# A change to a kernel

A Trainium2 kernel in raw Bass. Each change is traced through the code before it is run; then its result is given, and at the end why.

## The inputs

The reference program's inputs, by name, type and shape:

~~~text
x: float32 [1, 512, 512]
ctx_1024: float32 [1, 8192, 512]
itok_BxS_0_4095: int32 [1, 512]
itok_BxS2_1_4095: int32 [1, 8192]
L0_xattn_W_q: float32 [512, 512]
L0_xattn_b_q: float32 [512]
L0_xattn_W_kv: float32 [512, 1024]
L0_xattn_b_kv: float32 [1024]
L0_xattn_W_o: float32 [512, 512]
L0_xattn_b_o: float32 [512]
L0_attn_w_qkv: float32 [512, 1536]
L0_attn_w_o: float32 [512, 512]
L0_attn_log_scale: float32 [16]
L0_ffn_router_w: float32 [32, 512]
L0_ffn_router_bias: float32 [32]
L0_ffn_gate_w: float32 [32, 128, 512]
L0_ffn_up_w: float32 [32, 128, 512]
L0_ffn_down_w: float32 [32, 512, 128]
L0_ffn_sgate_w: float32 [512, 512]
L0_ffn_sup_w: float32 [512, 512]
L0_ffn_sdown_w: float32 [512, 512]
~~~

## The kernel

This version passes the check below. Parts that the changes do not touch are left out, as marked.

~~~python
import math
from contextlib import ExitStack
import concourse.bass as bass
from concourse import mybir
F32 = mybir.dt.float32
F32R = mybir.dt.float32r
I32 = mybir.dt.int32
ALU = mybir.AluOpType
ACT = mybir.ActivationFunctionType
AX = mybir.AxisListType.X
T = 512
D = 512
NKEY = 8192
NCH = 16
NE = 36
SCALE = 1.0 / math.sqrt(32.0)
EPS = 1e-5
MAGIC = 12582912.0
INV2PI = 0.15915494309189535
P2A = 6.28125
P2B = 0.0019350051879882812
P2C = 3.019915981956753e-07
HALF_PI = 1.5707963267948966
NEG = -1.0e30
class Engine:
    def __init__(self, e, sem):
        self.e, self.sem, self.n, self.seen = e, sem, 0, {}
    def wait(self, *marks):
        for m in marks:
            if m is None:
                continue
            if isinstance(m, list):
                self.wait(*m)
                continue
            sem, value = m
            if self.seen.get(id(sem), 0) < value:
                self.e.wait_ge(sem, value)
                self.seen[id(sem)] = value
    def sig(self, ins):
        self.n += 1
        ins.then_inc(self.sem, 1)
        return (self.sem, self.n)
    def last(self):
        return (self.sem, self.n) if self.n else None
class Lane:
    def __init__(self, sem):
        self.sem, self.n = sem, 0
    def dma(self, q, out, in_):
        out, in_ = (a.bitcast(F32) if a.dtype == F32R else a for a in (out, in_))
        q.e.dma_start(out, in_).then_inc(self.sem, 16)
        self.n += 16
        return (self.sem, self.n)
def build(nc, A, out):
    top = ExitStack()
    with top:
        def sem(name):
            return top.enter_context(nc.semaphore(name))
        PE = Engine(nc.tensor, sem("pe_done"))
        DV = Engine(nc.vector, sem("dve_done"))
        AC = Engine(nc.scalar, sem("act_done"))
        PL = Engine(nc.gpsimd, sem("pool_done"))
        SP = Engine(nc.sync, sem("sp_done"))
        lanes = []
        def lane(name):
            lanes.append(Lane(sem(name)))
            return lanes[-1]
        def stack():
            st = ExitStack()
            def sb(name, shape, dt=F32):
                return st.enter_context(nc.sbuf_tensor(name, shape, dt))
            return st, sb
        def barrier(but=()):
            marks = [x.last() for x in (PE, DV, AC, PL)] + [(l.sem, l.n) for l in lanes if l.n and l not in but]
            for x in (PE, DV, AC, PL, SP):
                x.wait(marks)
        def split(src, hi, lo, ready, free=None, lo_engine=None):
            AC.wait(ready, free)
            m = AC.sig(nc.scalar.copy(hi, src))
            x = lo_engine or DV
            x.wait(ready, free, m)
            return x.sig(x.e.tensor_tensor(lo, src, hi.bitcast(F32), ALU.subtract))
        def mm3(o, lh, ll, rh, rl, nk, first=True, last=True, between=None):
            for k in range(nk):
                for i, (a_, b_) in enumerate(((lh, rh), (lh, rl), (ll, rh))):
                    ins = nc.tensor.matmul(o, a_(k), b_(k), start=first and k + i == 0,
                                           stop=last and k == nk - 1 and i == 2)
                    if between and k + i < nk + 1:
                        between()
            return ins
        kscr = nc.dram_tensor("kscr", (4, NCH, 2, 128, 512), F32, kind="Internal").ap()
        vscr = nc.dram_tensor("vscr", (4, NCH, 128, 512), F32, kind="Internal").ap()
        cscr = nc.dram_tensor("cscr", (8, 2, 2, 16, 2, 512), F32, kind="Internal").ap()
        qscr = nc.dram_tensor("qscr", (4, 128, 4, 512), F32, kind="Internal").ap()
        wscr = nc.dram_tensor("wscr", (NE, 512), F32, kind="Internal").ap()
        PS = top.enter_context(nc.psum_tensor("PS", [128, 8, 512], F32))
        base, sbp = stack()
        ident = sbp("ident", [128, 128])
        cst = sbp("cst", [128, 48])
        ones = sbp("ones", [128, 32])
        X = sbp("X", [128, 4, 512])
        st6 = sbp("st6", [128, 4, 6])
        mv = sbp("mv", [128, 4, 2])
        rstd = sbp("rstd", [128, 4])
        epst = sbp("epst", [128, 1])
        hpi = sbp("hpi", [128, 1])
        l_c = lane("l_const")
        l_a = lane("l_a")
        l_b = lane("l_b")
        l_w = lane("l_w")
        t_const = l_c.dma(SP, ident[:, :], A["c_ident"])
        t_const = l_c.dma(SP, cst[:, :], A["cst"])
        t_ones = DV.sig(nc.vector.memset(ones[:, :], 1.0))
        DV.sig(nc.vector.memset(hpi[:, :], HALF_PI))
        t_eps = DV.sig(nc.vector.memset(epst[:, :], EPS))
        def warm(n, bank):
            for i in range(n):
                nc.tensor.matmul(PS[:, bank, 0:128], ident[:, :], ident[:, :], start=True, stop=True)
        def normalize(src, xn, t, ready):
            DV.wait(ready)
            m = DV.sig(nc.vector.bn_stats(st6[:, t, :], src[:, t, :]))
            DV.wait(m)
            m = DV.sig(nc.vector.bn_aggr(mv[:, t, :], st6[:, t, :]))
            AC.wait(m, t_eps)
            m = AC.sig(nc.scalar.activation(rstd[:, t:t + 1], mv[:, t, 1:2], ACT.Sqrt, bias=epst[:, 0:1]))
            DV.wait(m)
            m = DV.sig(nc.vector.reciprocal(rstd[:, t:t + 1], rstd[:, t:t + 1]))
            DV.wait(m)
            return DV.sig(nc.vector.tensor_scalar(xn[:, t, :], src[:, t, :], mv[:, t, 0:1], rstd[:, t:t + 1],
                                                  ALU.subtract, ALU.mult))
        def transpose_tile(xn, hT, lT, t, ready):
            PE.wait(ready, t_const)
            for c in range(4):
                ins = nc.tensor.transpose(PS[:, 4 + t, c * 128:(c + 1) * 128], xn[:, t, c * 128:(c + 1) * 128], ident[:, :])
            cols = slice(t * 128, (t + 1) * 128)
            return split(PS[:, 4 + t, :].rearrange("p (c n) -> p c n", c=4), hT[:, :, cols], lT[:, :, cols], PE.sig(ins))
        def transpose_split(blk, hT, lT, ready, free=None):
            PE.wait(ready, t_const, free)
            tr = []
            for c in range(4):
                for t in range(4):
                    ins = nc.tensor.transpose(PS[:, c, t * 128:(t + 1) * 128], blk(t, c), ident[:, :])
                tr.append(PE.sig(ins))
            done = []
            for c in range(4):
                done.append(split(PS[:, c, :], hT[:, c, :], lT[:, c, :], tr[c], free))
            return done
        cross, sbc = stack()
        nm = sbc("nm", [128, 16, 4])
        R = [sbc(f"R{i}", [128, 4, 512], F32R) for i in range(4)]
        cs2 = sbc("cs2", [128, 2, 4, 512])
        two, sbt = stack()
        Wh = sbt("Wh", [128, 4, 1024], F32R)
        Wl = sbt("Wl", [128, 4, 1024], F32R)
        khd = [sbt(f"khd{i}", [128, 4, 768], F32R) for i in range(2)]
        kh = [x_[:, :, 0:512] for x_ in khd]
        kl = sbt("kl", [128, 4, 512], F32R)
        qe = sbt("qe", [128, 4, 512])
        s1, sb1 = stack()
        mpart = sb1("mpart", [128, 16, 4, NCH])
        qh = sb1("qh", [128, 4, 512], F32R)
        ql = sb1("ql", [128, 4, 512], F32R)
        rel = [sb1(f"rel{i}", [128, 2, 2, 256]) for i in range(2)]
        l_q = lane("l_q")
        def write_parts(q, ln, parts, first=0):
            for i, p_ in enumerate(parts):
                m_ = ln.dma(q, qscr[first + i], p_[:, :, :])
            return m_
        def Qs(p_, ix, cols=slice(0, 512)):
            x_ = (Wh, Wl)[ix // 8]
            o_ = ix % 8 * 512
            return x_[p_, o_ // 1024, o_ % 1024 + cols.start:o_ % 1024 + cols.stop]
        s1b, sbx = stack()
        y = [sbx(f"y{i}", [128, 4, 512]) for i in range(1)]
        yh, yl = R[0:2], R[2:4]
        kr = [sbx(f"kr{i}", [128, 4, 512]) for i in range(2)]
        ks, vo = cs2[:, 0, :, :], [cs2[:, 1, :, :]]
        cs = [sbx(f"cs{i}", [128, 2, 512]) for i in range(2)]
        ang = sbx("ang", [128, 1536])
        nn = sbx("nn", [128, 1536])
        cosv = sbx("cosv", [128, 1536])
        sinv = sbx("sinv", [128, 1536])
        wq, wk, wv, xn, qsw = ks, vo[0], kr[1], qe, kr[1]
# ... lines 183 to 188 left out
        def load_input(c):
            return l_y.dma(SP, y[0][:, :, :], A["y"][c].rearrange("p (k n) -> p k n", k=4))
# ... lines 191 to 198 left out
        t_wv = l_wv.dma(SP, wv[:, :, :], wkv_[:, :, 512:1024])
        PE.wait(t_const)
        warm(40, 7)
        DV.wait(tp, t_const)
        m = DV.sig(nc.vector.tensor_copy(ang[:, :], posi))
        DV.wait(m)
# ... lines 205 to 210 left out
        for part in (P2A, P2B, P2C):
# ... lines 212 to 221 left out
        t_sin = AC.sig(nc.scalar.activation(sinv[:, :], ang[:, :], ACT.Sin))
        AC.wait(m, t_eps)
        AC.sig(nc.scalar.activation(cosv[:, :], cosv[:, :], ACT.Sin, scale=-1.0, bias=hpi[:, 0:1]))
        AC.wait(t_sin)
        t_cs = AC.sig(nc.scalar.mul(nn[:, 0:1024], sinv[:, 0:1024], -1.0))
        SP.wait(t_cs)
# ... lines 228 to 231 left out
        t_cscr = [(l.sem, l.n) for l in l_t]
# ... lines 233 to 248 left out
        def query_input():
            PE.wait(t_n)
            for t in range(4):
                for c in range(4):
                    ins = nc.tensor.transpose(PS[:, t, c * 128:(c + 1) * 128], xn[:, t, c * 128:(c + 1) * 128], ident[:, :])
                cols = slice(t * 128, (t + 1) * 128)
                t_q.append(split(PS[:, t, :].rearrange("p (c n) -> p c n", c=4), xh[:, :, cols], xl[:, :, cols], PE.sig(ins)))
        def project_queries():
            PE.wait(t_q, t_wqs)
            for g in range(4):
                o = PS[:, (4, 5, 0, 1)[g], :]
                ins = mm3(o, lambda k: wqh[:, k, g * 128:(g + 1) * 128], lambda k: wql[:, k, g * 128:(g + 1) * 128],
                          lambda k: xh[:, k, :], lambda k: xl[:, k, :], 4)
                m_ = PE.sig(ins)
                AC.wait(m_)
                ev.append(AC.sig(nc.scalar.activation(qe[:, g, :], o, ACT.Identity, bias=cst[:, 8 + g:9 + g])))
                if g == 0:
                    ev_sign.append(AC.sig(nc.scalar.activation(sinq, sinv[:, 1024:1536], ACT.Copy, scale=cst[:, 20:21])))
            return m_
        ev_sign, qrot, qhm = [], {}, {}
        def rotate_query(g):
            z, x_ = qsw[:, g, :], qe[:, g, :]
            DV.wait(ev[g], ev_sign, t_wvs)
            m_ = DV.sig(nc.vector.stream_shuffle(z, x_, halves))
            DV.wait(m_)
            a = DV.sig(nc.vector.tensor_tensor(x_, x_, cosq, ALU.mult))
            b_ = DV.sig(nc.vector.tensor_tensor(z, z, sinq, ALU.mult))
            DV.wait(a, b_)
            qrot[g] = DV.sig(nc.vector.tensor_tensor(x_, x_, z, ALU.add))
        def query_high(g):
            AC.wait(qrot[g])
            qhm[g] = AC.sig(nc.scalar.copy(qh[:, g, :], qe[:, g, :]))
        def query_low():
            DV.wait(qhm[3], qrot[3])
            t_ql = DV.sig(nc.vector.tensor_tensor(ql[:, :, :], qe[:, :, :], qh[:, :, :].bitcast(F32), ALU.subtract))
            SP.wait(qhm[3], t_ql)
            qout.append(write_parts(SP, l_q, (qh, ql)))
        qout = []
        l_cs = [lane(f"l_cs{i}") for i in range(2)]
        l_ko = lane("l_ko")
        l_lo = lane("l_lo")
        l_vo = lane("l_vo")
        yin, yhm, ylm, csm = {}, {}, {}, {}
        k_use, kh_out, kl_out, v_out, khm, khd_m, kl_m = {}, {}, {}, {}, {}, {}, {}
        kev, ropes = {}, {}
        halves = [(i + 16) % 32 for i in range(32)]
        maxfree, cycle, half = [None] * 3, [0], {}
        bank = [0, [None, None]]
        slot, events = [0], {}
        def at_slot(n, fn, *a_):
            events.setdefault(n, []).append((fn, a_))
        def tick():
            for fn, a_ in events.pop(slot[0], []):
                fn(*a_)
            slot[0] += 1
        def load_y(c):
            if c < NCH:
                SP.wait(yhm.get(c - 1), ylm.get(c - 1))
                yin[c] = load_input(c)
        def load_cs(c):
            if c < NCH:
                SP.wait(ropes.get((c - 2, 3)))
                for r in range(0, 128, 32):
                    csm[c] = l_cs[c % 2].dma(SP, cs[c % 2][r:r + 32, :, :],
                                             cscr[c // 2, c % 2].rearrange("s f t n -> (s f) t n"))
        def y_high(c, k):
            AC.wait(yin[c], k_use.get(c - 2))
            yhm[c] = AC.sig(nc.scalar.copy(yh[c % 2][:, k, :], y[0][:, k, :]))
        def y_low(c):
            PL.wait(yin[c], k_use.get(c - 2), yhm[c])
            ylm[c] = PL.sig(nc.gpsimd.tensor_tensor(yl[c % 2][:, :, :], y[0][:, :, :], yh[c % 2][:, :, :].bitcast(F32),
                                                    ALU.subtract))
            load_y(c + 1)
        def rope(c, g):
            x, z, ct = kr[c % 2][:, g, :], ks[:, g, :], cs[c % 2]
            DV.wait(kev[c][g], t_wqs, ropes.get((c - 1, g)))
            m = DV.sig(nc.vector.stream_shuffle(z, x, halves))
            E = PL if c else DV
# ... lines 327 to 330 left out
            ropes[c, g] = E.sig(E.e.tensor_tensor(x, x, z, ALU.add))
            E.wait(ropes[c, g], max_last.get(c - 2))
            khd_m[c, g] = E.sig(E.e.tensor_tensor(khd[c % 2][:, g, 512:768], x[:, 0:256], x[:, 256:512], ALU.subtract))
            if g == 3:
                load_cs(c + 2)
        def key_high(c, g):
            x_ = khd[c % 2]
            AC.wait(ropes[c, g], max_last.get(c - 2), kh_out.get(c - 2))
            khm[c, g] = AC.sig(nc.scalar.copy(x_[:, g, 0:512], kr[c % 2][:, g, :]))
        def key_low(c):
            PL.wait(khm[c, 3], kl_out.get(c - 1), k_use[-1])
            kl_m[c] = PL.sig(nc.gpsimd.tensor_tensor(kl[:, :, :], kr[c % 2][:, :, :], kh[c % 2][:, :, :].bitcast(F32),
                                                     ALU.subtract))
            SP.wait(khm[c, 3])
            kh_out[c] = l_ko.dma(SP, kscr[:, c, 0].rearrange("g p n -> p g n"), kh[c % 2][:, :, :])
            SP.wait(kl_m[c])
            kl_out[c] = l_lo.dma(SP, kscr[:, c, 1].rearrange("g p n -> p g n"), kl[:, :, :])
        def score_pairs(c, g, qp, which, left, right):
            for t in range(2):
                qt = 2 * qp + t
                for hd in range(4):
                    rows = slice(32 * hd, 32 * hd + 32)
                    keys = slice(256, 512) if hd // 2 == which else slice(512, 768)
                    o = PS[:, 2 * (left if hd // 2 == which else right) + hd % 2, t * 256:(t + 1) * 256]
                    ins = nc.tensor.matmul(o, qh[rows, g, qt * 128:(qt + 1) * 128], khd[c % 2][rows, g, keys],
                                           start=True, stop=True)
            return PE.sig(ins)
        def relu(i, b, m):
            AC.wait(m)
            return AC.sig(nc.scalar.activation(rel[i][:, :, :, :],
                                               PS[:, 2 * b:2 * b + 2, :].rearrange("p j (t n) -> p j t n", t=2), ACT.Relu))
        def larger(c, g, qp, hp, i, b, *marks):
            DV.wait(*marks)
            for j in range(2):
                for t in range(2):
                    m = DV.sig(nc.vector.tensor_tensor_reduce(
                        out=rel[i][:, j, t, :], in0=PS[:, 2 * b + j, t * 256:(t + 1) * 256], in1=rel[i][:, j, t, :],
                        scale=1.0, scalar=NEG, op0=ALU.add, op1=ALU.max,
                        accum_out=mpart[:, 4 * (2 * hp + j) + g, 2 * qp + t, c:c + 1]))
            return m
        def maxima_1(c, i):
            g, qp = i // 2, i % 2
            r = [(cycle[0] + j) % 3 for j in range(3)]
            PE.wait(qhm[g], khm[c, g], khd_m[c, g], maxfree[r[0]], maxfree[r[1]])
            m = score_pairs(c, g, qp, 0, r[0], r[1])
            half[c, i] = r, relu(0, r[1], m)
        def maxima_2(c, i):
            g, qp = i // 2, i % 2
            r, t_r = half.pop((c, i))
            cycle[0] += 1
            PE.wait(maxfree[r[2]], t_r)
            max_last[c] = m = score_pairs(c, g, qp, 1, r[1], r[2])
            maxfree[r[2]] = t_l = relu(1, r[2], m)
            maxfree[r[1]] = larger(c, g, qp, 1, 0, r[1], m, t_r)
            maxfree[r[0]] = larger(c, g, qp, 0, 1, r[0], t_l)
        max_last = {}
        kp = [kh[0], kl, kh[1]]
        vt = [qe[:, i, :].rearrange("p (j n) -> p j n", j=4) for i in range(3)]
        l_qs = lane("l_qs")
        l_k = [lane(f"l_k{i}") for i in range(3)]
        l_v = [lane(f"l_v{i}") for i in range(3)]
        NB = 4 * NCH
        kin, vin, qk_use, pv_use = {}, {}, {}, {}
        def load_k(n):
            if n >= NB:
                return
            g, c = n // NCH, n % NCH
            i = n % 3
            SP.wait(pv_use.get(n - 3), qk_use.get(n - 3))
            for row, part in ((0, 0), (32, 0), (64, 1)):
                kin[n] = l_k[i].dma(SP, kp[i][row:row + 32, :, :], kscr[g, c, part].rearrange("(h p) n -> p h n", h=4))
            vin[n] = l_v[i].dma(SP, vt[i], vscr[g, c].rearrange("p (j n) -> p j n", j=4))
        yin[1], yhm[0], ylm[0] = t_y1, t_y0s, t_y0s
        SP.wait(t_cscr[0])
        load_cs(0)
        SP.wait(t_cscr[1])
        load_cs(1)
        PE.wait(t_wks)
        def at(u, m, fn, *a_):
            at_slot(12 * u + m, fn, *a_)
        for g, u in enumerate((4, 5, 7, 9)):
            at(u, 0, rope, 0, g)
            at(u, 1, rotate_query, g)
            at(u + 1, 4, key_high, 0, g)
            at(u + 1, 8, query_high, g)
        at(12, 0, query_low)
        for c in range(NCH):
            if c + 1 < NCH:
                d = 0 if c else 4
                for k, (u, m) in enumerate(((0, 9), (1, 4), (1, 9), (2, 4))):
                    at(8 * c + u + d, m, y_high, c + 1, k)
                at(8 * c + 2 + d, 4, y_low, c + 1)
            for g in range(4):
                if c:
                    at(8 * c + g + 1, 10, rope, c, g)
                    at(8 * c + g + 5, 4, key_high, c, g)
            at(8 * c + (8 if c else 11), 5, key_low, c)
            for i in range(8):
                n = 8 * c + i
                m = max(12 * (6 + n), 12 * 10 + 11 * n)
                at_slot(m + 2, maxima_1, c, i)
                at_slot(m + 7, maxima_2, c, i)
        for c in range(NCH):
            kev[c] = []
            for u in range(8):
                if c == 0 and u == 3:
                    query_input()
                if c == 0 and u == 4:
# ... lines 439 to 443 left out
                bank[0] += 1
                PE.wait(yhm[c], ylm[c], bank[1][b])
                H, L = yh[c % 2], yl[c % 2]
                if u < 4:
# ... lines 448 to 458 left out
                if u < 4:
                    AC.wait(kl_m.get(c - 2), list(qrot.values()) if c == 1 else None)
                    m = AC.sig(nc.scalar.activation(kr[c % 2][:, u, :], PS[:, 6 + b, :], ACT.Identity,
                                                    bias=cst[:, 12 + u:13 + u]))
                    kev[c].append(m)
                else:
                    AC.wait(v_out.get(c - 1))
                    m = AC.sig(nc.scalar.copy(vo[0][:, :, (u - 4) * 128:(u - 3) * 128],
                                              PS[:, 6 + b, :].rearrange("p (g n) -> p g n", g=4)))
                bank[1][b] = m
                tick()
            SP.wait(m)
            v_out[c] = l_vo.dma(SP, vscr[:, c].rearrange("g p n -> p g n"), vo[0][:, :, :])
        while events:
            tick()
        SP.wait(k_use[NCH - 1], qout, kh_out[NCH - 1], kl_out[NCH - 1], v_out[NCH - 1], max_last[NCH - 2])
        for i, w_ in enumerate((0, 1, 0)):
            for j, x_ in enumerate((Wh, Wl)):
                t_qst = l_qs.dma(SP, x_[32 * i:32 * i + 32, :, :].rearrange("p a b -> p (a b)")
                                 .rearrange("p (h m) -> p h m", h=2),
                                 qscr[w_].rearrange("(j h p) g n -> p j h (g n)", j=2, h=2)[:, j])
        load_k(0)
        load_k(1)
        PL.wait(max_last[NCH - 2], kh_out[NCH - 2], kl_out[NCH - 1])
        for i in range(2):
            PL.sig(nc.gpsimd.memset(kp[i][96:97, :, :].bitcast(F32), 1.0))
        DV.wait(DV.last())
        t_nm = DV.sig(nc.vector.tensor_reduce(nm[:, :, :], mpart[:, :, :, :], AX, ALU.max, negate=True))
        barrier([l_qs] + l_k + l_v)
        s1b.close()
        s1.close()
        s2, sb2 = stack()
        nmT = sb2("nmT", [16, 512], F32R)
        P = [sb2(f"P{i}", [128, 4, 512]) for i in range(4)]
        acc = [[sb2(f"acc{g}{i}", [128, 4, 512]) for i in range(2)] for g in range(2)]
        rec = sb2("rec", [128, 512])
        on = [sb2(f"on{i}", [128, 512]) for i in range(2)]
        pr2 = sb2("pr2", [128, 512])
        tm2 = sb2("tm2", [128, 512])
        n2 = sb2("n2", [128, 512])
        ex = sb2("ex", [128, 4])
        for qt in range(4):
            ins = nc.tensor.transpose(PS[0:16, 0, qt * 128:(qt + 1) * 128], nm[:, :, qt], ident[:, :])
        m = PE.sig(ins)
        warm(18, 1)
        AC.wait(m)
        t_nmT = AC.sig(nc.scalar.copy(nmT[:, :], PS[0:16, 0, :]))
        t_k1 = PL.sig(nc.gpsimd.memset(kp[2][96:97, :, :].bitcast(F32), 1.0))
        SP.wait(t_nmT)
        for j, x_ in enumerate((Wh, Wl)):
            t_qmx = l_q.dma(SP, x_[96:97, :, :], nmT[8 * j:8 * j + 8, :])
        t_pos = l_a.dma(SP, n2[:, :], A["c_pos"].to_broadcast([128, 512]))
        t_wo = l_w.dma(SP, acc[1][0][:, :, :], A["wo_x"].rearrange("(k p) n -> p k n", p=128))
        t_ex = AC.sig(nc.scalar.activation(ex[:, :], cst[:, 4:8], ACT.Exp))
        PL.wait(t_pos, t_ex, t_k1)
        def pool(ins):
            m_ = PL.sig(ins)
            PL.wait(m_)
            return m_
        pool(nc.gpsimd.tensor_scalar(pr2[:, :], n2[:, :], cst[:, 2:3], None, ALU.mult))
        for g in range(4):
            a = cs2[:, 1, g, :]
            pool(nc.gpsimd.tensor_scalar(a, pr2[:, :], ex[:, g:g + 1], None, ALU.mult))
            pool(nc.gpsimd.tensor_scalar(n2[:, :], a, INV2PI, MAGIC, ALU.mult, ALU.add))
            pool(nc.gpsimd.tensor_scalar(n2[:, :], n2[:, :], MAGIC, None, ALU.subtract))
            for part in (P2A, P2B, P2C):
                pool(nc.gpsimd.tensor_scalar(tm2[:, :], n2[:, :], part, None, ALU.mult))
                pool(nc.gpsimd.tensor_tensor(a, a, tm2[:, :], ALU.subtract))
            t_ang2 = pool(nc.gpsimd.tensor_scalar(a, a, 3.1415925, -3.1415925, ALU.min, ALU.max))
        spfree = [t_nmT, None, None]
        npair = 0
        Pfree, expm, accm = {}, {}, {}
        O, DEN = PS[:, 6, :], PS[:, 7, :]
        dfree = None
        total = NB * 4
        PE.wait(t_qst, t_qmx, t_k1, t_ones)
        accfree = [None, None]
        final = {}
        def on_pe(kt):
            return kt % 8 == 7
        def denominators(g):
            PE.wait(accm[64 * g + 62], accm[64 * g + 61])
            for i in range(2):
                for hd in range(4):
                    ins = nc.tensor.matmul(PS[32 * hd:32 * hd + 32, 7, :], ones[:, :], acc[g % 2][i][:, hd, :],
                                           start=False, stop=i == 1)
            accfree[g % 2] = final[g] = PE.sig(ins)
        def outputs(g):
            DV.wait(final[g])
            m_ = DV.sig(nc.vector.reciprocal(rec[:, :], DEN))
            DV.wait(m_, onm[g])
            free = m_
            o = on[g % 2]
            m_ = DV.sig(nc.vector.tensor_tensor(o[:, :], o[:, :], rec[:, :], ALU.mult))
            DV.wait(m_)
            m_ = DV.sig(nc.vector.tensor_scalar(o[:, :], o[:, :], cst[:, 16 + g:17 + g], None, ALU.add))
            DV.wait(m_)
            m_ = DV.sig(nc.vector.tensor_copy(R[0][:, g, :], o[:, :]))
            DV.wait(m_)
            return free, DV.sig(nc.vector.tensor_tensor(R[1][:, g, :], o[:, :], R[0][:, g, :].bitcast(F32), ALU.subtract))
        onm = {}
        def scores(p):
            s, pr = p // 2, p % 2
            n, j = s // 4, s % 4
            g = s // 64
            b = p % 3
            PE.wait(kin[n], spfree[b])
            for i in range(2):
                hd = 2 * pr + i
                ins = nc.tensor.matmul(PS[:, 2 * b + i, :], kp[n % 3][0:97, hd, j * 128:(j + 1) * 128],
                                       Qs(slice(0, 97), 4 * hd + g), start=True, stop=True)
            m = PE.sig(ins)
            if j == 3:
                qk_use[n] = m
            AC.wait(m, Pfree.get(s - 4), accm.get(s - 4))
            expm[s, pr] = spfree[b] = AC.sig(nc.scalar.activation(
                P[s % 4][:, 2 * pr:2 * pr + 2, :], PS[:, 2 * b:2 * b + 2, :], ACT.Exp, scale=SCALE))
        def add_up(s):
# ... lines 577 to 583 left out
            if nth < 2:
                DV.wait(accfree[g % 2], t_wos if g == 1 else None)
                accm[s] = DV.sig(nc.vector.tensor_copy(a[:, :, :], P[s % 4][:, :, :]))
            else:
                DV.wait(accm[before])
                accm[s] = DV.sig(nc.vector.tensor_tensor(a[:, :, :], a[:, :, :], P[s % 4][:, :, :], ALU.add))
        def values(z):
            n, j = z // 4, z % 4
            g, kt = z // 64, z % 64
            PE.wait(vin[n], expm[z, 0], expm[z, 1])
            if kt == 0:
                PE.wait(onm.get(g - 1))
            for hd in range(4):
                ins = nc.tensor.matmul(PS[32 * hd:32 * hd + 32, 6, :], vt[n % 3][:, j, 32 * hd:32 * hd + 32],
                                       P[z % 4][:, hd, :], start=kt == 0, stop=kt == 63)
            if kt == 63:
                m = PE.sig(ins)
                AC.wait(m)
                onm[g] = AC.sig(nc.scalar.copy(on[g % 2][:, :], O))
            if on_pe(kt):
                if kt == 7:
                    PE.wait(dfree)
                for hd in range(4):
                    ins = nc.tensor.matmul(PS[32 * hd:32 * hd + 32, 7, :], ones[:, :], P[z % 4][:, hd, :],
                                           start=kt == 7, stop=False)
            Pfree[z] = pv_use[n] = PE.sig(ins)
            if j == 3:
                load_k(n + 3)
        load_k(2)
        queue, turn = [], 0
# ... lines 614 to 641 left out
        W = [sbe(f"We{i}", [128, 1536]) for i in range(3)]
# ... lines 643 to 649 left out
        QK = [[sbq(f"QK{i}{w_}", [128, 4, 512], F32R) for w_ in "hl"] for i in range(2)]
        def project(extra, xn, hT, lT, between=None):
            if extra is not None:
                for qt in range(4):
                    m_ = DV.sig(nc.vector.tensor_tensor(X[:, qt, :], X[:, qt, :], extra, ALU.add))
                DV.wait(m_)
            norm, done = [], []
            for qt in range(6):
                if qt < 4:
                    PE_m = PE.sig(mm3(PS[:, qt, :], lambda k: R[0][:, k, qt * 128:(qt + 1) * 128],
                                      lambda k: R[1][:, k, qt * 128:(qt + 1) * 128],
                                      lambda k: R[2][:, k, :], lambda k: R[3][:, k, :], 4))
                    DV.wait(PE_m)
                    m_ = DV.sig(nc.vector.tensor_tensor(X[:, qt, :], X[:, qt, :], PS[:, qt, :], ALU.add))
                    norm.append(normalize(X, xn, qt, m_))
                if qt >= 4:
                    warm(6, 7)
                if qt >= 2:
                    done.append(transpose_tile(xn, hT, lT, qt - 2, norm[qt - 2]))
            return done, PE_m
# ... lines 670 to 688 left out
        l_w3 = [lane(f"l_w3{i}") for i in range(3)]
        t_w3 = [l_w3[p_].dma(SP, w3[p_][:, :, :], A["w_qkv"].rearrange("(k p) n -> p k n", p=128)[:, :, p_ * 512:(p_ + 1) * 512])
                for p_ in range(3)]
        AC.wait(t_ang2)
        m = AC.sig(nc.scalar.activation(cs2[:, 0, :, :], cs2[:, 1, :, :], ACT.Abs))
        AC.wait(m, t_eps)
        AC.sig(nc.scalar.activation(cs2[:, 1, :, :], cs2[:, 1, :, :], ACT.Sin))
        t_sin = AC.sig(nc.scalar.activation(cs2[:, 0, :, :], cs2[:, 0, :, :], ACT.Sin, scale=-1.0, bias=hpi[:, 0:1]))
        def split_w3(p_, free=None):
            return split(w3[p_][:, :, :], w3h[p_][:, :, :], w3l[p_][:, :, :], t_w3[p_], free, PL)
        t_ws = [split_w3(0)]
        t_xT, t_used = project(bo, xn2, R[0], R[1])
        t_ws += [split_w3(1), split_w3(2, t_used)]
        DV.wait(t_sin)
        t_cs2 = DV.sig(nc.vector.tensor_scalar(cs2[:, 1, :, :], cs2[:, 1, :, :], cst[:, 20:21], None, ALU.mult))
        for i in range(2):
            t_mxz = PL.sig(nc.gpsimd.memset(mxz[i][:, :, :], 0.0))
        AC.wait(t_const)
        AC.sig(nc.scalar.copy(idr[:, :], ident[:, :]))
        AC.sig(nc.scalar.activation(onr[:, :], ident[:, :], ACT.Identity, scale=0.0, bias=1.0))
        AC.wait(t_mask)
        t_mkr = AC.sig(nc.scalar.copy(mkr[:, :], mask))
        evs, hl2, rot, hi = {}, {}, {}, {}
        def rotate(part, g):
            x, y_ = qk[part][:, g, :], xsw[part][:, g, :]
            DV.wait(evs[part][g], t_cs2, t_xT)
            a_ = DV.sig(nc.vector.stream_shuffle(y_, x, halves))
            DV.wait(a_)
            a_ = DV.sig(nc.vector.tensor_tensor(x, x, cs2[:, 0, g, :], ALU.mult))
            b_ = DV.sig(nc.vector.tensor_tensor(y_, y_, cs2[:, 1, g, :], ALU.mult))
            DV.wait(a_, b_)
            rot[part, g] = DV.sig(nc.vector.tensor_tensor(x, x, y_, ALU.add))
        def parts(part, g):
            AC.wait(rot[part, g])
            hi[part, g] = AC.sig(nc.scalar.copy(QK[part][0][:, g, :], qk[part][:, g, :]))
        def low_part(part, g):
            DV.wait(hi[part, g], rot[part, g])
            hl2[part, g] = DV.sig(nc.vector.tensor_tensor(QK[part][1][:, g, :], qk[part][:, g, :],
                                                          QK[part][0][:, g, :].bitcast(F32), ALU.subtract))
# ... lines 728 to 730 left out
        turn = [0]
        def row_maxima(g, qt, hp, b):
            w = 128 * (qt + 1)
            PE.wait(hi[0, g], hi[1, g], pairfree[b], t_mkr)
            for hd in (2 * hp, 2 * hp + 1):
                nc.tensor.matmul(PS[:, 2 * b + hd % 2, 0:w], QK[0][0][rows[hd], g, qt * 128:(qt + 1) * 128],
                                 QK[1][0][rows[hd], g, 0:w], start=True, stop=False)
            for hd in (2 * hp, 2 * hp + 1):
                ins = nc.tensor.matmul(PS[:, 2 * b + hd % 2, w - 128:w], idr[:, :], mkr[:, 0:128], start=False, stop=True)
            DV.wait(PE.sig(ins), t_nmt.get(g - 2), t_mxz)
            pairfree[b] = mred[g] = DV.sig(nc.vector.tensor_reduce(
                mxz[g % 2][:, qt, 64 * hp:64 * hp + 64:32], PS[:, 2 * b:2 * b + 2, 0:w], AX, ALU.max, negate=True))
        early = [(g, qt, hp) for g in range(2) for qt in (3, 2, 1, 0) for hp in range(2)]
        def between_values():
            if slots[0] >= 18 and slots[0] % 3 == 2 and early:
                row_maxima(*early.pop(0), turn[0] % 2)
                turn[0] += 1
            slots[0] += 1
        slots = [0]
        for part in range(3):
            PE.wait(t_ws[part], t_xT)
            evs[part] = []
            for u in range(4):
                o = PS[:, (4 if part != 1 else 0) + u, :]
                if part == 2:
                    PE.wait(evs[0][u])
                    if u == 0:
                        pairfree[0], pairfree[1] = evs[1][1], evs[1][3]
# ... lines 759 to 796 left out
        def shifts(g):
            b = 2
            PE.wait(mred[g], pairfree[b])
            for qt in range(4):
                ins = nc.tensor.transpose(PS[:, 2 * b, qt * 128:(qt + 1) * 128], mxz[g % 2][:, qt, :], ident[:, :])
            t_nmt[g] = PE.sig(ins)
            AC.wait(t_nmt[g], st_use.get(g - 2))
            pairfree[b] = t_nmz[g] = AC.sig(nc.scalar.copy(nmz[g % 2][:, :], PS[:, 2 * b, :]))
# ... lines 805 to 827 left out
        def values(n):
            g, j = bursts[n]
            w = 512 - 128 * j
            PE.wait(ex2[n], oc_free.get(g - 1), pairfree[3])
            for hd in range(4):
                nc.tensor.matmul(PS[rows[hd], 6, 128 * j:512], V2[:, j, 128 * g + 32 * hd:128 * g + 32 * hd + 32],
                                 Pt[n % 3][:, hd, 0:w], start=j == 0, stop=j == 3)
            for hd in range(4):
                ins = nc.tensor.matmul(PS[rows[hd], 7, 128 * j:512], ones[:, :], Pt[n % 3][:, hd, 0:w],
                                       start=j == 0, stop=j == 3)
            pfree[n] = m = PE.sig(ins)
            if j == 3:
                AC.wait(m, t_at.get(g - 2))
                c_ = AC.sig(nc.scalar.copy(oc[g % 2][:, :], PS[:, 6, :]))
                DV.wait(m)
                r_ = DV.sig(nc.vector.reciprocal(rc[g % 2][:, :], PS[:, 7, :]))
                oc_free[g] = [c_, r_]
                DV.wait(c_, r_)
                m = DV.sig(nc.vector.tensor_tensor(oc[g % 2][:, :], oc[g % 2][:, :], rc[g % 2][:, :], ALU.mult))
                t_at[g] = split(oc[g % 2][:, :], R[0][:, g, :], R[1][:, g, :], m)
        for i, x_ in enumerate(early):
# ... lines 849 to 869 left out
        t_xT, _ = project(None, xn2, R[0], R[1])
# ... lines 871 to 892 left out
        def load_e(e):
            if e >= NE:
                return
            SP.wait(es.get(e - 3))
            win[e] = l_e[e % 3].dma(SP, W[e % 3][:, :], A["w_e"][e])
        def load_wb(e):
            if e >= NE:
                return
            SP.wait(hm.get(e - 3))
            wbin[e] = l_wb[e % 3].dma(SP, wb[e % 3][:, :], wscr[e:e + 1, :].to_broadcast([128, 512]))
        def split_e(e):
            if e < NE:
                es[e] = split(W[e % 3][:, :], Eh[e % 4][:, :], El[e % 4][:, :], win[e], dn.get(e - 4), PL)
# ... lines 906 to 954 left out
        def weights_out():
            PE.wait(t_rp)
            for t in range(4):
                ins = nc.tensor.transpose(PS[0:32, 0, t * 128:(t + 1) * 128], rp[:, t, :], ident[:, :])
            m = PE.sig(ins)
            AC.wait(m, t_wT0)
            m = AC.sig(nc.scalar.copy(wT[0:32, :], PS[0:32, 0, :]))
            SP.wait(m)
            t_ws = l_c.dma(SP, wscr, wT[:, :])
            return t_ws
        PE.wait(t_xT)
        def weigh(e):
            x = hf_[e % 2][:, :]
            DV.wait(um[e], wbin[e])
            m_ = DV.sig(nc.vector.tensor_tensor(x, x, wb[e % 3][:, :], ALU.mult))
            hm[e] = split(x, hh[e % 2][:, :], hl_[e % 2][:, :], m_, dn.get(e - 2))
        for e in range(NE + 2):
            if e < NE:
                if e >= 1:
                    split_e(e + 1)
                H, L = Eh[e % 4], El[e % 4]
# ... lines 976 to 988 left out
                G, U = PS[:, 4 + 2 * (e % 2), :], PS[:, 5 + 2 * (e % 2), :]
# ... lines 990 to 997 left out
            if e >= 2:
                z = e - 2
                PE.wait(hm[z])
                H, L = Eh[z % 4][:, 1024:1536], El[z % 4][:, 1024:1536]
# ... lines 1002 to 1012 left out
        SP.wait([(l.sem, l.n) for l in lanes if l.n])
# ... lines 1014 to 1017 left out
INV_FREQ = None
def kernel(**inputs):
# ... lines 1020 to 1023 left out
    I = {k: np.asarray(v) for k, v in inputs.items()}
# ... lines 1025 to 1046 left out
    cst = np.zeros((128, 48), f)
# ... lines 1048 to 1073 left out
    feed, A = {}, {}
    for name, a in ar.items():
        a = np.ascontiguousarray(a)
        feed["in_" + name] = a
        A[name] = nc.dram_tensor("in_" + name, a.shape, _mybir.dt.from_np(a.dtype), kind="ExternalInput").ap()
    out = nc.dram_tensor("out_0", (1, 512, 512), _mybir.dt.float32, kind="ExternalOutput").ap()
# ... lines 1080 to 1083 left out
~~~

## The check

Each version is built for the chip and then run in the instruction-level simulator with its race detector on. The run must end, and the outputs must be finite and agree with the reference within bounds. A version can fail by a data race, a semaphore race, a deadlock, NaN or inf, wrong values, a read of memory that it has not written, or a refusal by the build. The simulator fills memory that was never written with NaN and refuses most reads of bytes that still belong to an earlier tile.

## Change 1, to the kernel above

~~~diff
--- before.py
+++ after.py
@@ -103,6 +103,7 @@
         rstd = sbp("rstd", [128, 4])
         epst = sbp("epst", [128, 1])
         hpi = sbp("hpi", [128, 1])
+        ex = sbp("ex", [128, 4])
         l_c = lane("l_const")
         l_a = lane("l_a")
         l_b = lane("l_b")
@@ -112,6 +113,8 @@
         t_ones = DV.sig(nc.vector.memset(ones[:, :], 1.0))
         DV.sig(nc.vector.memset(hpi[:, :], HALF_PI))
         t_eps = DV.sig(nc.vector.memset(epst[:, :], EPS))
+        AC.wait(t_const)
+        t_ex = AC.sig(nc.scalar.activation(ex[:, :], cst[:, 4:8], ACT.Exp))
         def warm(n, bank):
             for i in range(n):
                 nc.tensor.matmul(PS[:, bank, 0:128], ident[:, :], ident[:, :], start=True, stop=True)
@@ -155,6 +158,7 @@
         kh = [x_[:, :, 0:512] for x_ in khd]
         kl = sbt("kl", [128, 4, 512], F32R)
         qe = sbt("qe", [128, 4, 512])
+        nmT = sbt("nmT", [128, 512], F32R)
         s1, sb1 = stack()
         mpart = sb1("mpart", [128, 16, 4, NCH])
         qh = sb1("qh", [128, 4, 512], F32R)
@@ -173,10 +177,9 @@
         y = [sbx(f"y{i}", [128, 4, 512]) for i in range(1)]
         yh, yl = R[0:2], R[2:4]
         kr = [sbx(f"kr{i}", [128, 4, 512]) for i in range(2)]
-        ks, vo = cs2[:, 0, :, :], [cs2[:, 1, :, :]]
+        ks, vo = sbx("ks", [128, 4, 512]), [sbx("vo", [128, 4, 512])]
         cs = [sbx(f"cs{i}", [128, 2, 512]) for i in range(2)]
-        ang = sbx("ang", [128, 1536])
-        nn = sbx("nn", [128, 1536])
+        ang, nn = [cs2[:, i, :, :].rearrange("p a b -> p (a b)")[:, 0:1536] for i in range(2)]
         cosv = sbx("cosv", [128, 1536])
         sinv = sbx("sinv", [128, 1536])
         wq, wk, wv, xn, qsw = ks, vo[0], kr[1], qe, kr[1]
@@ -285,7 +288,7 @@
             qout.append(write_parts(SP, l_q, (qh, ql)))
         qout = []
         l_cs = [lane(f"l_cs{i}") for i in range(2)]
-        l_ko = lane("l_ko")
+        l_ko = [lane(f"l_ko{i}") for i in range(2)]
         l_lo = lane("l_lo")
         l_vo = lane("l_vo")
         yin, yhm, ylm, csm = {}, {}, {}, {}
@@ -342,7 +345,7 @@
             kl_m[c] = PL.sig(nc.gpsimd.tensor_tensor(kl[:, :, :], kr[c % 2][:, :, :], kh[c % 2][:, :, :].bitcast(F32),
                                                      ALU.subtract))
             SP.wait(khm[c, 3])
-            kh_out[c] = l_ko.dma(SP, kscr[:, c, 0].rearrange("g p n -> p g n"), kh[c % 2][:, :, :])
+            kh_out[c] = l_ko[c % 2].dma(SP, kscr[:, c, 0].rearrange("g p n -> p g n"), kh[c % 2][:, :, :])
             SP.wait(kl_m[c])
             kl_out[c] = l_lo.dma(SP, kscr[:, c, 1].rearrange("g p n -> p g n"), kl[:, :, :])
         def score_pairs(c, g, qp, which, left, right):
@@ -383,13 +386,70 @@
             maxfree[r[2]] = t_l = relu(1, r[2], m)
             maxfree[r[1]] = larger(c, g, qp, 1, 0, r[1], m, t_r)
             maxfree[r[0]] = larger(c, g, qp, 0, 1, r[0], t_l)
+        angle_steps, trig, wave = [], [None] * 4, {}
+        def load_positions():
+            SP.wait(t_cscr, list(qrot.values()))
+            wave["pos"] = l_a.dma(SP, cosv[:, 0:512], A["c_pos"].to_broadcast([128, 512]))
+        def first_angle():
+            DV.wait(wave["pos"], t_ex)
+            wave["pr"] = DV.sig(nc.vector.tensor_scalar(cosv[:, 512:1024], cosv[:, 0:512], cst[:, 2:3], None, ALU.mult))
+        def angle_step(g, k):
+            a, n_ = cs2[:, 1, g, :], cs2[:, 0, g, :]
+            DV.wait(trig[g] if k else wave["pr"])
+            if k == 0:
+                ins = nc.vector.tensor_scalar(a, cosv[:, 512:1024], ex[:, g:g + 1], None, ALU.mult)
+            elif k == 1:
+                ins = nc.vector.tensor_scalar(n_, a, INV2PI, MAGIC, ALU.mult, ALU.add)
+            elif k == 2:
+                ins = nc.vector.tensor_scalar(n_, n_, MAGIC, None, ALU.subtract)
+            elif k < 6:
+                ins = nc.vector.scalar_tensor_tensor(a, n_, -(P2A, P2B, P2C)[k - 3], a, ALU.mult, ALU.add)
+            else:
+                ins = nc.vector.tensor_scalar(a, a, 3.1415925, -3.1415925, ALU.min, ALU.max)
+            trig[g] = DV.sig(ins)
+        def wave_step(g, k):
+            a, n_ = cs2[:, 1, g, :], cs2[:, 0, g, :]
+            AC.wait(wave[g, k - 1] if k else trig[g])
+            if k == 0:
+                ins = nc.scalar.activation(n_, a, ACT.Abs)
+            elif k == 1:
+                ins = nc.scalar.activation(a, a, ACT.Sin, scale=cst[:, 20:21])
+            else:
+                ins = nc.scalar.activation(n_, n_, ACT.Sin, scale=-1.0, bias=hpi[:, 0:1])
+            wave[g, k] = AC.sig(ins)
         max_last = {}
         kp = [kh[0], kl, kh[1]]
         vt = [qe[:, i, :].rearrange("p (j n) -> p j n", j=4) for i in range(3)]
-        l_qs = lane("l_qs")
+        l_qs = [lane(f"l_qs{i}") for i in range(2)]
         l_k = [lane(f"l_k{i}") for i in range(3)]
         l_v = [lane(f"l_v{i}") for i in range(3)]
         NB = 4 * NCH
+        l_nm = [lane(f"l_nm{g}") for g in range(4)]
+        t_qst, t_nmg, t_qmx, nm_free = {}, {}, {}, {}
+        def hot(n):
+            for _ in range(n):
+                nc.tensor.matmul(PS[:, 7, :], qh[:, 0, 0:128], qh[:, 0, :], start=True, stop=True)
+        def load_queries():
+            SP.wait(k_use[NCH - 1], k_use[NCH - 2], qout)
+            for i, w_ in enumerate((0, 1, 0)):
+                for j, x_ in enumerate((Wh, Wl)):
+                    t_qst[j] = l_qs[j].dma(SP, x_[32 * i:32 * i + 32, :, :].rearrange("p a b -> p (a b)")
+                                           .rearrange("p (h m) -> p h m", h=2),
+                                           qscr[w_].rearrange("(j h p) g n -> p j h (g n)", j=2, h=2)[:, j])
+        def maxima_out(g):
+            DV.wait(DV.last())
+            t_nmg[g] = DV.sig(nc.vector.tensor_reduce(nm[:, g:16:4, :], mpart[:, g:16:4, :, :], AX, ALU.max, negate=True))
+        def maxima_rows(g):
+            PE.wait(t_nmg[g], bank[1][0], nm_free.get(g - 1))
+            for qt in range(4):
+                ins = nc.tensor.transpose(PS[0:4, 6, qt * 128:(qt + 1) * 128], nm[:, g:16:4, qt], ident[:, :])
+            AC.wait(PE.sig(ins))
+            nm_free[g] = m = AC.sig(nc.scalar.copy(nmT[32 * g:32 * g + 4, :], PS[0:4, 6, :]))
+            SP.wait(m, k_use[NCH - 1], k_use[NCH - 2])
+            for j, x_ in enumerate((Wh, Wl)):
+                t_qmx[g] = l_nm[g].dma(SP, x_[96:97, :, :].rearrange("p a b -> p (a b)")
+                                       .rearrange("p (h g n) -> p h g n", h=2, g=4)[:, :, g, :],
+                                       nmT[32 * g + 2 * j:32 * g + 2 * j + 2, :])
         kin, vin, qk_use, pv_use = {}, {}, {}, {}
         def load_k(n):
             if n >= NB:
@@ -408,31 +468,45 @@
         PE.wait(t_wks)
         def at(u, m, fn, *a_):
             at_slot(12 * u + m, fn, *a_)
+        def first_key(c):
+            return 8 * c - (4 if c == NCH - 1 else 0)
         for g, u in enumerate((4, 5, 7, 9)):
             at(u, 0, rope, 0, g)
             at(u, 1, rotate_query, g)
             at(u + 1, 4, key_high, 0, g)
             at(u + 1, 8, query_high, g)
         at(12, 0, query_low)
+        at(26, 0, load_positions)
+        at(28, 0, first_angle)
+        for g in range(4):
+            for k in range(7):
+                at(29 + 7 * g + k, 0, angle_step, g, k)
+            for k in range(3):
+                at(64 + 3 * g + k, 11, wave_step, g, k)
         for c in range(NCH):
             if c + 1 < NCH:
                 d = 0 if c else 4
                 for k, (u, m) in enumerate(((0, 9), (1, 4), (1, 9), (2, 4))):
-                    at(8 * c + u + d, m, y_high, c + 1, k)
-                at(8 * c + 2 + d, 4, y_low, c + 1)
+                    at(8 * c + u + d, m - (7 if c == 14 else 0), y_high, c + 1, k)
+                at(8 * c + 2 + d, 4 - (7 if c == 14 else 0), y_low, c + 1)
             for g in range(4):
                 if c:
-                    at(8 * c + g + 1, 10, rope, c, g)
-                    at(8 * c + g + 5, 4, key_high, c, g)
-            at(8 * c + (8 if c else 11), 5, key_low, c)
+                    at(first_key(c) + g + 1, 10, rope, c, g)
+                    at(first_key(c) + g + 5, 4, key_high, c, g)
+            at(first_key(c) + (8 if c else 11), 5, key_low, c)
             for i in range(8):
                 n = 8 * c + i
-                m = max(12 * (6 + n), 12 * 10 + 11 * n)
+                m = max(12 * (6 + n), 12 * 10 + 11 * n) - 2 * max(0, n - 8 * 14)
                 at_slot(m + 2, maxima_1, c, i)
                 at_slot(m + 7, maxima_2, c, i)
-        for c in range(NCH):
-            kev[c] = []
-            for u in range(8):
+                if c == NCH - 1 and i % 2:
+                    at_slot(m + 9, maxima_out, i // 2)
+                    at_slot(m + 17, maxima_rows, i // 2)
+        order = [(c, u) for c in range(NCH - 2) for u in range(8)]
+        order += [(NCH - 2 + v % 2, 4 * h + u) for h in range(2) for v in range(2) for u in range(4)]
+        for c, u in order:
+            kev.setdefault(c, [])
+            if True:
                 if c == 0 and u == 3:
                     query_input()
                 if c == 0 and u == 4:
@@ -467,71 +541,37 @@
                                               PS[:, 6 + b, :].rearrange("p (g n) -> p g n", g=4)))
                 bank[1][b] = m
                 tick()
-            SP.wait(m)
-            v_out[c] = l_vo.dma(SP, vscr[:, c].rearrange("g p n -> p g n"), vo[0][:, :, :])
+            if u == 7:
+                SP.wait(m)
+                v_out[c] = l_vo.dma(SP, vscr[:, c].rearrange("g p n -> p g n"), vo[0][:, :, :])
+                if c == NCH - 1:
+                    load_queries()
+        PE.wait(bank[1][1])
         while events:
             tick()
-        SP.wait(k_use[NCH - 1], qout, kh_out[NCH - 1], kl_out[NCH - 1], v_out[NCH - 1], max_last[NCH - 2])
-        for i, w_ in enumerate((0, 1, 0)):
-            for j, x_ in enumerate((Wh, Wl)):
-                t_qst = l_qs.dma(SP, x_[32 * i:32 * i + 32, :, :].rearrange("p a b -> p (a b)")
-                                 .rearrange("p (h m) -> p h m", h=2),
-                                 qscr[w_].rearrange("(j h p) g n -> p j h (g n)", j=2, h=2)[:, j])
+            if slot[0] % 3 == 0:
+                hot(1)
+        SP.wait(max_last[NCH - 2], kh_out[NCH - 2], v_out[NCH - 1], qout)
         load_k(0)
+        SP.wait(kh_out[NCH - 1], kl_out[NCH - 1])
         load_k(1)
-        PL.wait(max_last[NCH - 2], kh_out[NCH - 2], kl_out[NCH - 1])
-        for i in range(2):
-            PL.sig(nc.gpsimd.memset(kp[i][96:97, :, :].bitcast(F32), 1.0))
-        DV.wait(DV.last())
-        t_nm = DV.sig(nc.vector.tensor_reduce(nm[:, :, :], mpart[:, :, :, :], AX, ALU.max, negate=True))
-        barrier([l_qs] + l_k + l_v)
+        barrier(l_qs + l_k + l_v + l_nm)
         s1b.close()
         s1.close()
         s2, sb2 = stack()
-        nmT = sb2("nmT", [16, 512], F32R)
         P = [sb2(f"P{i}", [128, 4, 512]) for i in range(4)]
         acc = [[sb2(f"acc{g}{i}", [128, 4, 512]) for i in range(2)] for g in range(2)]
         rec = sb2("rec", [128, 512])
         on = [sb2(f"on{i}", [128, 512]) for i in range(2)]
-        pr2 = sb2("pr2", [128, 512])
-        tm2 = sb2("tm2", [128, 512])
-        n2 = sb2("n2", [128, 512])
-        ex = sb2("ex", [128, 4])
-        for qt in range(4):
-            ins = nc.tensor.transpose(PS[0:16, 0, qt * 128:(qt + 1) * 128], nm[:, :, qt], ident[:, :])
-        m = PE.sig(ins)
-        warm(18, 1)
-        AC.wait(m)
-        t_nmT = AC.sig(nc.scalar.copy(nmT[:, :], PS[0:16, 0, :]))
-        t_k1 = PL.sig(nc.gpsimd.memset(kp[2][96:97, :, :].bitcast(F32), 1.0))
-        SP.wait(t_nmT)
-        for j, x_ in enumerate((Wh, Wl)):
-            t_qmx = l_q.dma(SP, x_[96:97, :, :], nmT[8 * j:8 * j + 8, :])
-        t_pos = l_a.dma(SP, n2[:, :], A["c_pos"].to_broadcast([128, 512]))
+        t_k1 = [PL.sig(nc.gpsimd.memset(kp[i][96:97, :, :].bitcast(F32), 1.0)) for i in range(3)]
         t_wo = l_w.dma(SP, acc[1][0][:, :, :], A["wo_x"].rearrange("(k p) n -> p k n", p=128))
-        t_ex = AC.sig(nc.scalar.activation(ex[:, :], cst[:, 4:8], ACT.Exp))
-        PL.wait(t_pos, t_ex, t_k1)
-        def pool(ins):
-            m_ = PL.sig(ins)
-            PL.wait(m_)
-            return m_
-        pool(nc.gpsimd.tensor_scalar(pr2[:, :], n2[:, :], cst[:, 2:3], None, ALU.mult))
-        for g in range(4):
-            a = cs2[:, 1, g, :]
-            pool(nc.gpsimd.tensor_scalar(a, pr2[:, :], ex[:, g:g + 1], None, ALU.mult))
-            pool(nc.gpsimd.tensor_scalar(n2[:, :], a, INV2PI, MAGIC, ALU.mult, ALU.add))
-            pool(nc.gpsimd.tensor_scalar(n2[:, :], n2[:, :], MAGIC, None, ALU.subtract))
-            for part in (P2A, P2B, P2C):
-                pool(nc.gpsimd.tensor_scalar(tm2[:, :], n2[:, :], part, None, ALU.mult))
-                pool(nc.gpsimd.tensor_tensor(a, a, tm2[:, :], ALU.subtract))
-            t_ang2 = pool(nc.gpsimd.tensor_scalar(a, a, 3.1415925, -3.1415925, ALU.min, ALU.max))
-        spfree = [t_nmT, None, None]
+        spfree = [None, None, None]
         npair = 0
         Pfree, expm, accm = {}, {}, {}
         O, DEN = PS[:, 6, :], PS[:, 7, :]
         dfree = None
         total = NB * 4
-        PE.wait(t_qst, t_qmx, t_k1, t_ones)
+        PE.wait(list(t_qst.values()), t_k1, t_ones)
         accfree = [None, None]
         final = {}
         def on_pe(kt):
@@ -562,7 +602,7 @@
             n, j = s // 4, s % 4
             g = s // 64
             b = p % 3
-            PE.wait(kin[n], spfree[b])
+            PE.wait(kin[n], spfree[b], t_qmx[g])
             for i in range(2):
                 hd = 2 * pr + i
                 ins = nc.tensor.matmul(PS[:, 2 * b + i, :], kp[n % 3][0:97, hd, j * 128:(j + 1) * 128],
@@ -689,18 +729,11 @@
         l_w3 = [lane(f"l_w3{i}") for i in range(3)]
         t_w3 = [l_w3[p_].dma(SP, w3[p_][:, :, :], A["w_qkv"].rearrange("(k p) n -> p k n", p=128)[:, :, p_ * 512:(p_ + 1) * 512])
                 for p_ in range(3)]
-        AC.wait(t_ang2)
-        m = AC.sig(nc.scalar.activation(cs2[:, 0, :, :], cs2[:, 1, :, :], ACT.Abs))
-        AC.wait(m, t_eps)
-        AC.sig(nc.scalar.activation(cs2[:, 1, :, :], cs2[:, 1, :, :], ACT.Sin))
-        t_sin = AC.sig(nc.scalar.activation(cs2[:, 0, :, :], cs2[:, 0, :, :], ACT.Sin, scale=-1.0, bias=hpi[:, 0:1]))
         def split_w3(p_, free=None):
             return split(w3[p_][:, :, :], w3h[p_][:, :, :], w3l[p_][:, :, :], t_w3[p_], free, PL)
         t_ws = [split_w3(0)]
         t_xT, t_used = project(bo, xn2, R[0], R[1])
         t_ws += [split_w3(1), split_w3(2, t_used)]
-        DV.wait(t_sin)
-        t_cs2 = DV.sig(nc.vector.tensor_scalar(cs2[:, 1, :, :], cs2[:, 1, :, :], cst[:, 20:21], None, ALU.mult))
         for i in range(2):
             t_mxz = PL.sig(nc.gpsimd.memset(mxz[i][:, :, :], 0.0))
         AC.wait(t_const)
@@ -711,7 +744,7 @@
         evs, hl2, rot, hi = {}, {}, {}, {}
         def rotate(part, g):
             x, y_ = qk[part][:, g, :], xsw[part][:, g, :]
-            DV.wait(evs[part][g], t_cs2, t_xT)
+            DV.wait(evs[part][g], t_xT, wave[g, 1], wave[g, 2])
             a_ = DV.sig(nc.vector.stream_shuffle(y_, x, halves))
             DV.wait(a_)
             a_ = DV.sig(nc.vector.tensor_tensor(x, x, cs2[:, 0, g, :], ALU.mult))
~~~

### Trace

1. Hunks in order.
- `ex` moves to `base`; its Exp is issued at the start.
- `nmT` becomes [128, 512] in stack `two`.
- `ks`, `vo` get own tensors; `ang`, `nn` alias `cs2`.
- `l_ko` becomes two lanes.
- New `load_positions`, `first_angle`, `angle_step`, `wave_step` (`cosv`, `cs2`), `hot` (bank 7), `load_queries`, `maxima_out`, `maxima_rows` (bank 6, `nmT`, Wh/Wl row 96); lanes `l_qs`, `l_nm`.
- Schedule: chunk 15's keys four units earlier, `y_high`/`y_low` of chunk 15 seven slots earlier, maxima shifted for n > 112, order 14K, 15K, 14V, 15V.
- Tail waits, barrier and row-96 memsets change; the Pool angle block goes.
- `scores` waits `t_qmx[g]`; `rotate` waits `wave`.

2. Unseen code. Lines 327-330, 439-443 and 448-458 (where `k_use` is set) are left out. `at` multiplies by 12, so one unit is taken as 12 ticks: main loop = slots 0..1535.

3. Space. `s1b` gains `ks` and `vo` (16384 B) and loses `ang`, `nn` (12288 B); `nmT` adds 2048 B, `ex` 16 B. Sum per partition in phase 1:
- base: 512+192+128+8192+96+32+16+4+4+16 = 9192
- cross: 256+32768+16384 = 49408
- two: 32768+24576+8192+8192+2048 = 75776
- s1: 4096+8192+8192+8192 = 28672
- s1b: 8192+16384+16384+8192+12288 = 61440

Total 224488 B. The Trainium skill, "SBUF — State Buffer", gives 224 KiB active (229376 B) and about 208 KiB (212992 B) once the DMA scratch is reserved. The passing version sums to 224488−6160 = 218328 B, already above 212992, so the working limit is higher. Against 229376 the margin is 4888 B, less padding and whatever lines 183-188 allocate. The printed tensors fit.

4. Dictionary lookups at build time. Chunk 15 keys occupy units 116-119; `first_key(15)` = 116.
- `rope(15,g)` at unit 117+g slot 10, after `kev[15][g]` from unit 116+g.
- `y_high(15,·)` at slots 1346, 1353, 1358, 1365; `y_low(15)` at 1365, registered after; both precede unit 116 (slot 1392).
- Slot 1346 lies in unit 112; `k_use.get(13)` was set by chunk 13, units 104-111.
- `maxima_1(14,i)`: m = 12(118+i)−2i = 1416+10i. `key_high(14,g)` at 1408+12g; g=3: 1444 against 1478.
- `maxima_1(15,i)`: m = 1496+10i; `key_high(15,3)` at 1492.
- `key_low(14)` at 1445, `key_low(15)` at 1493, after `khm[c,3]`.
- `wave_step` starts at unit 64, `angle_step` ends at unit 56.

Every key exists when read.

5. Is `kr[1]` free for chunk 15? Its writer waits `kl_m.get(c - 2)`. `key_low(13)` is at unit 112 slot 5, before unit 116, and it waited `khm[13,3]`. Closed.

6. `khd[1]`, shared by chunks 13 and 15: does chunk 15 overwrite it while chunk 13's score matmuls read it? Writers:
- `E.wait(ropes[c, g], max_last.get(c - 2))` then the write of `khd[c % 2][:, g, 512:768]`.
- `key_high`, at 1456+12g.

`maxima_2(13,i)`: n = 104+i ≤ 111, no shift; m = max(1320+12i, 1264+11i) = 1320+12i, slot 1327+12i, last at 1411. `rope(15,0)` is at 12·117+10 = 1414, so `max_last[13]` already holds the final mark, by three slots. `kh_out.get(13)` was set at 1349. No overlap.

7. `ks` and `cs`. `rope(14,g)` at 1366+12g, `rope(15,g)` at 1414+12g with `ropes.get((c - 1, g))` set. `load_cs(15)` is issued in `rope(13,3)` (unit 108). `kl` is guarded by `kl_out.get(c - 1)`. Ordered.

8. `vo[0]`: 14V fills units 120-123, its DMA sets `v_out[14]`, 15V waits `v_out.get(c - 1)`. 14V waits `v_out[13]`. Sound.

9. `load_queries` overwrites Wh/Wl rows 0-95 after `k_use[15]`, `k_use[14]`, `qout`. It runs after unit 127, so it sees the final `k_use` values; whether those mark the last projection matmul lies in the left-out lines.

10. `maxima_rows(g)` slots: i = 2g+1, m+17 = 1523+20g: 1523, 1543, 1563, 1583. Slot 1523 = 12·126+11 lies inside the main loop, at the last tick of unit 126, the one after `bank[1][b] = m`.
- Bank 6: `PE.wait(t_nmg[g], bank[1][0], …)`. Which b unit 126 uses is left out. If b = 0, the wait covers its copy and unit 127 uses bank 7. If b = 1, unit 127 writes bank 6 waiting only on the older `bank[1][0]`, racing the copy `nm_free[0]`. The tail's `PE.wait(bank[1][1])` for `hot` works with either parity; with a counter from 0 read before `bank[0] += 1`, even units get b = 0.
- The row-96 DMA: `SP.wait(m, k_use[NCH - 1], k_use[NCH - 2])`, then a write into `x_[96:97]`, columns h·2048+g·512, of Wh and Wl.

11. Does that DMA race unit 127? At slot 1523, `k_use[15]` is at best the mark of unit 126's matmuls. Unit 127 (c=15, u=7) is issued afterwards and, as a value projection, reads the split weights over all 128 partitions. The passing tail waits `k_use[NCH - 1]` before overwriting Wh/Wl, which shows the projections read them. For g = 0 the flat columns written are 0:512 and 2048:2560, that is `Wh[96, 0, 0:512]` and `Wh[96, 2, 0:512]`. `t_wv` loads `wkv_[:, :, 512:1024]`, so values sit in columns 512:1024 and keys in 0:512, if Wh keeps that layout. Unit 127 then reads only 512:1024, and the key columns were last read in unit 119, covered by `k_use[15]`. g = 1 (columns 512:1024) comes at 1543, after the loop. Disjoint bytes.

12. `maxima_out(g)` at m+9 follows `maxima_2(15,2g+1)` at m+7; `DV.wait(DV.last())` covers `mpart[:, g:16:4]`. Index 4·hd+g matches `Qs(…, 4 * hd + g)`: j = hd//2, h = hd%2, offset h·2048+g·512. The copy moves partitions 0:4 to 32g, a quadrant start; the original has no printed ScalarE copy with a partition shift, and the Trainium skill does not say whether it is allowed.

13. Angles. `load_positions` overwrites `cosv[:, 0:512]` after both `t_cscr` lanes and `qrot`. `first_angle` writes `cosv[:, 512:1024]` behind `wave["pos"]`. `cs2` slices (old `ang`, `nn`): DVE writes follow transitively from `t_cscr`, which followed `t_cs`, and from `qrot`. Each `wave_step` waits its predecessor, and `trig[g]` is final by unit 64. `hpi` is seen through the earlier `AC.wait(m, t_eps)`. sin(s·a) = s·sin(a) for a sign column.

14. Tail. `load_k(0)` writes `kh[0]` rows 0-95 after `max_last[14]`, `kh_out[14]`; reader `key_low(14)` is covered since SP waited `kl_m[14]`. It reads `kscr[0,0]`, both parts: `kl_out[0]` was waited only by Pool, and SP later waited `kl_m`, so ordered transitively. `vt[0]` (`qe`) follows `qout`. `load_k(1)` waits both last stores. Row-96 memsets follow the barrier, which includes `l_ko`, `l_lo` and PE. Each `l_nm[g]` and `l_qs[j]` is waited only at its full count. `hot` writes bank 7 behind `bank[1][1]`; maxima use banks 0-5.

15. Weighing. No certain fault emerged. Possible, in order met: SBUF overflow from unprinted tensors (margin under 5 KiB), refusal of the shifted copy, a bank-6 race if parity differs. The riskiest new access is `maxima_rows(0)` at slot 1523, closed by the wait on `bank[1][0]` and by the column split of Wh/Wl. The forecast is a pass.

Verdict before the run: it passes the check (chance of passing: 57 in 100).

### Result

The version passed the check. It also gave the right result on a Trainium2 chip.

## Why change 1 passed

A near version failed with a data race:

~~~text
RaceCondition: Single-core race (core 0)
WRITE(kl) without proper synchronization with prior op READ(kl) that updates l_lo to 256, but this WRITE only waited on l_lo >= 240. Both are SDMA packets (numbered per (queue, engine) ring, over the whole run, in the order their producers registered them): prior is packets on HWDGE queue of SP (qSPDynamicHW) engines 0,1,2,3,4,5,6,7,8,9,10,11,12,13,14,15 (#143 on engine 0); current is packets on HWDGE queue of SP (qSPDynamicHW) engines 0,1,2,3,4,5,6,7,8,9,10,11,12,13,14,15 (#163 on engine 0): the two DMAs spray these bytes over their engines differently (or the simulator does not know which en [cut]
[cut]
~~~

From that version to this one:

~~~diff
--- before.py
+++ after.py
@@ -552,5 +552,7 @@
             if slot[0] % 3 == 0:
                 hot(1)
+        SP.wait(max_last[NCH - 2], kh_out[NCH - 2], v_out[NCH - 1], qout)
         load_k(0)
+        SP.wait(kh_out[NCH - 1], kl_out[NCH - 1])
         load_k(1)
         barrier(l_qs + l_k + l_v + l_nm)
~~~

The weakest place is the tail. `kp = [kh[0], kl, kh[1]]`, so `load_k(1)` writes rows 0-95 of `kl`, which `key_low(15)` has just handed to a store: `kl_out[c] = l_lo.dma(SP, kscr[:, c, 1]…, kl[:, :, :])`. Each store adds 16, so `kl_out[14]` is 240 and `kl_out[15]` is 256.

The original kernel covered this with `kl_out[NCH - 1]` in its one tail wait, which the change splits in two and the near version lacks. In the near version SP knew only 240, likely through `SP.wait(kl_m[c])` behind Pool's `kl_out.get(c - 1)`. That matches the message: the write "only waited on l_lo >= 240" against a read that "updates l_lo to 256". `SP.wait(kh_out[NCH - 1], kl_out[NCH - 1])` raises the wait to 256.

The rule comes from the Trainium skill, "DMA: Bandwidth & Descriptors": nothing orders DMAs across the 16 engines, and the issuing engine must wait for the earlier DMA's full completion count; a shared queue does not replace that. The message agrees: both DMAs sit on SP's queue, but they spray the bytes differently or the simulator cannot tell; here a 128-partition store meets 32-row loads.

The other added wait guards `kh[0]` and `vscr` before `load_k(0)`; its `qout` had already been waited for in `load_queries`. No run of a version lacking only that line is shown.

The trace in hindsight. Step 14 decided it with "`load_k(1)` waits both last stores", but did not state that `kp[1]` is `kl`, and step 15 ranked `maxima_rows(0)` as riskiest instead. The sums (224488 B, margin 4888 B) and slots (1411, 1414, 1523) recount correctly.

Steps 2, 9, 10 and 11 rested on left-out lines or guesses: 12 ticks per unit, where `k_use` is set, bank parity, the column layout of Wh/Wl. The pass settles the space doubt, although 224488 B exceeds the skill's figure of about 208 KiB, and shows no bank-6 race in the detector. The chip result shows the partition-shifted copy into `nmT` working.

To carry over. When a change splits or thins a combined wait before a phase boundary, resolve each alias (here `kp[1]` is `kl`). Then check that a wait covers the completion of the last DMA that read a buffer before another DMA reuses it, even when both are issued from the same queue but spray the bytes differently over the engines.
